# A change to a kernel

A Trainium2 kernel in raw Bass. Each change is traced through the code before it is run; then its result is given, and at the end why.

## The inputs

The reference program's inputs, by name, type and shape:

~~~text
L0_attn_h: float32 [2, 1024, 256]
L0_attn_Wq_c: float32 [256, 64]
L0_attn_Wq_up: float32 [64, 2048]
L0_attn_Wk: float32 [256, 128]
L0_attn_Wv: float32 [256, 128]
L0_attn_W_comp: float32 [4096, 128]
L0_attn_q_norm_w: float32 [128]
L0_attn_k_norm_w: float32 [128]
L0_attn_sink: float32 [16]
L0_attn_Wg: float32 [4, 512, 256]
L0_attn_Wo: float32 [1024, 256]
L0_ffn_weight: float32 [256, 256]
L0_ffn_bias: float32 [256]
~~~

## The kernel

This version passes the check below. Parts that the changes do not touch are left out, as marked.

~~~python
from contextlib import ExitStack
import concourse.bass as bass
import numpy as np
from concourse import mybir
BATCH, SEQ, HID = 2, 1024, 256
HEADS, D, QC = 16, 128, 64
BLK, WIN = 16, 64
ROPE = 64
GROUPS, INTER = 4, 256
CAP = 50.0
P = 128
NT = BATCH * SEQ // P
EARLY = 12
SPREAD = 2.0 ** 3.5
TPB = SEQ // P
NBLK = SEQ // BLK
PAIRS = HEADS // 2
KC = HID // P
VW = D + 1
SPAN = WIN + SEQ
SCALE = float(D) ** -0.5
TAB = 2 * ROPE
MASKED = -1e30
SUB = 8
CHUNKS = BATCH * TPB
# ... lines 26 to 39 left out
def build(nc, h, wqc, wqup, wk, wv, wcomp, qnw, knw, sink, wg, wo, fw, fb, rope_t, block_t, window_t, out):
    f32, bf16, i32 = mybir.dt.float32, mybir.dt.bfloat16, mybir.dt.int32
    f32r, f16 = mybir.dt.float32r, mybir.dt.float16
    ALU, ACT, AX = mybir.AluOpType, mybir.ActivationFunctionType, mybir.AxisListType
# ... lines 44 to 46 left out
    with ctx:
# ... lines 48 to 52 left out
        def sem(name):
            return ctx.enter_context(nc.semaphore(name))
        H = sb("H", [P, NT, HID])
        ident = sb("ident", [P, P])
        rope_s = sb("rope_s", [P, TPB, TAB])
# ... lines 58 to 60 left out
        wqup_p = sb("wqup_p", [P, 2, HEADS * D], f32r)
        xcT = sb("xcT", [P, NT * P], f32r)
        kT = sb("kT", [P, 2, BATCH * SPAN], f16)
        V = sb("V", [P, 2 * NT, VW])
# ... lines 65 to 68 left out
        CW = sb("CW", [P, CHUNKS, HID])
        wqc2 = over("wqc2", [P, 2, KC, 2, QC], f32r)
        wfT = sb("wfT", [P, KC, HID])
        fb_s = sb("fb_s", [P, HID])
        sinkb = sb("sinkb", [P, HEADS])
        e0, e1w, skp, skm = (sb(n, [P, HEADS]) for n in ("e0", "e1w", "skp", "skm"))
        e1 = sb("e1", [P, PAIRS])
        qw, kw, wqk = (sb(n, [P, 1]) for n in ("qw", "kw", "wqk"))
# ... lines 77 to 91 left out
        K = room_K[:, :].rearrange("p (t d) -> p t d", d=D)
# ... lines 93 to 95 left out
        sq = part(room_wg, 0, "p (a d) -> p a d", d=D)
        sqk = part(room_wgT, 0, "p (a d) -> p a d", d=D)
        rt1 = part(room_comp, 2048, "p (a d) -> p a d", HEADS * ROPE, d=ROPE)
        rt2 = part(room_comp, 3072, "p (a d) -> p a d", HEADS * ROPE, d=ROPE)
        wqup_s, rest = (CW[:, TPB * n:TPB * (n + 1), :].rearrange("p a n -> p (a n)") for n in range(2))
        fw_s = part(rest, 0, "p (k n) -> p k n", KC * HID, k=KC)
        wkv_s = part(rest, 512, "p (k n) -> p k n", KC * 2 * D, k=KC)
        wqc_s = part(rest, 1024, "p (k n) -> p k n", KC * QC, k=KC)
        ones = rest[:, 1280:1408]
        tables, window = rest[:, 1408:1408 + P + NBLK], rest[:, 1600:1664]
        fw_a, fw_b = (part(room_comp, 512 * n, "p (k n) -> p k n", KC * HID, k=KC) for n in range(2))
        E = part(room_comp, 0, "p (c a q) -> p c a q", c=2, q=WIN)
        Pm = part(room_wg, 0, "p (c a q) -> p c a q", c=2, q=WIN)
        ao = part(room_wg, 2048, "p (c a d) -> p c a d", c=2, d=D)
        qp = part(room_K, 0, "p (h a d) -> p h a d", h=2, d=D // 2).bitcast(f16)
        qT = part(room_h, 0, "p (h a q) -> p h a q", h=2, q=P // 2).bitcast(f16)
        Ec = part(room_h, 3072, "p (n a) -> p n a", HEADS * NBLK, a=HEADS)
        x1T = part(room_h, 2048, "p (k n) -> p k n", KC * P, k=KC)
# ... lines 114 to 116 left out
        PcT = part(room_wo, 1024, "p (a q) -> p a q", TPB * P, q=P)
        ssk = sb("ssk", [P, NT + 1])
# ... lines 119 to 123 left out
        nx, ny, nu, nt = (sb(n, [P, NT + 2]) for n in ("nx", "ny", "nu", "nt"))
        PS = ctx.enter_context(nc.psum_tensor("PS", [P, 8 * 512], f32))
        def bank(b, n=1):
            return PS[:, 512 * b:512 * (b + n)]
        s_h = [sem(f"s_h{g}") for g in range(4)]
        s_tab, s_blk, s_comp, s_wg, s_wo, s_wk, s_wqc, s_wq, s_small = (sem(n) for n in (
            "s_tab", "s_blk", "s_comp", "s_wg", "s_wo", "s_wk", "s_wqc", "s_wq", "s_small"))
        s_id = sem("s_id")
        s_ps = sem("s_ps")
        s_eva, s_evd = sem("s_eva"), sem("s_evd")
# ... lines 134 to 139 stand in the diff
        s_sm, s_e, s_keep = sem("s_sm"), sem("s_e"), sem("s_keep")
        s_cwa, s_cwd, s_cww, s_cwr = sem("s_cwa"), sem("s_cwd"), sem("s_cww"), sem("s_cwr")
        s_setp, s_sets, s_setd = sem("s_setp"), sem("s_sets"), sem("s_setd")
        p_q, p_sw, p_cs, p_o, p_qt, p_pv, p_ct, p_at, p_xt, p_f = (sem(n) for n in (
            "p_q", "p_sw", "p_cs", "p_o", "p_qt", "p_pv", "p_ct", "p_at", "p_xt", "p_f"))
        a_sq, a_tanh, a_es, a_ec, a_qt, a_ct, a_at, a_xt = (sem(n) for n in (
            "a_sq", "a_tanh", "a_es", "a_ec", "a_qt", "a_ct", "a_at", "a_xt"))
        d_nq, d_nl, g_rs = sem("d_nq"), sem("d_nl"), sem("g_rs")
        d_red, d_qn, d_rope, d_add, d_cmax, d_rc, d_ql, d_ao, d_al, d_fr, d_y = (sem(n) for n in (
            "d_red", "d_qn", "d_rope", "d_add", "d_cmax", "d_rc", "d_ql", "d_ao", "d_al", "d_fr", "d_y"))
        g_mask, g_cn, g_rl, g_x1, g_xb, g_out = (sem(n) for n in ("g_mask", "g_cn", "g_rl", "g_x1", "g_xb", "g_out"))
        s_out, s_qt = sem("s_out"), sem("s_qt")
        s_chain = sem("s_chain")
        def qbank(hf):
            return bank(2 * hf, 2)
        def ffn_bank(mid):
            return bank(7) if mid else bank(6)
        def wait(eng, s, value):
            if value > 0:
                eng.wait_ge(s, value)
        def groups(t):
            return t % TPB + 1
# ... lines 162 to 176 stand in the diff
            return qbank(hf).rearrange("p (a d) -> p a d", d=D)
        def key_parts(g):
            if g == 4:
# ... lines 180 to 199 stand in the diff
            for g in ours(mine, G_CW, 8):
                eng.wait_ge(s_ps, G_CW + g + 1)
                copy(staged[:, 2 * g:2 * g + 2, :], two(G_CW + g)).then_inc(s_cwd if mine else s_cwa, 1)
# ... lines 203 to 210 stand in the diff
                    eng.wait_ge(s_lo, at + g - first + 1)
                    return
            if G_WE <= g < G_CW:
                eng.wait_ge(s_wl, g - G_WE + 1)
                return
            if G_CW <= g < G_FT:
# ... lines 217 to 223 stand in the diff
            for i in range(-1, NT + 2):
                body(i, *(0 <= i + 1 - n < NT for n in range(4)))
        block_ctx = ctx.enter_context(nc.Block())
        @block_ctx.sync
# ... lines 228 to 241 stand in the diff
                    heads = slice(8 * hf, 8 * hf + 8)
                    sp.wait_ge(ready, 2 * t + hf + 1)
                    sp.dma_start(qT[:, n, heads, :], qp[:, n, heads, :].rearrange("p a d -> p (a d)"),
                                 transpose=True).then_inc(s_qt, 16)
            for i in range(-1, NT + 2):
                if i == 0:
                    sp.wait_ge(s_cwa, 5)
                    sp.wait_ge(s_cwd, 3)
                    sp.dma_start(cw_rows, staged.rearrange("p h c -> p (h c)")).then_inc(s_cww, 16)
                if i + 1 < NT:
                    queries(i + 1)
                if i == 0:
                    sp.wait_ge(s_cww, 16)
                    sp.dma_start(CW[:, :, :], cw_rows.rearrange("(g i) (h c) -> (i h) g c", i=SUB, h=HEADS)).then_inc(s_cwr, 16)
                if i >= 2:
                    sp.wait_ge(g_out, i - 1)
                    sp.dma_start(out_v[(i - 2) * P:(i - 1) * P, :], res[:, :]).then_inc(s_out, 16)
            sp.wait_ge(s_out, 16 * NT + 16)
        @block_ctx.tensor
        def _(pe):
# ... lines 262 to 285 stand in the diff
                        for n, (hp, wp) in enumerate(PARTS):
# ... lines 287 to 294 stand in the diff
                                            start=m == k == 0, stop=m == BLK - 1 and k == KC - 1)
            end(last)
            pe.wait_ge(s_wr, 2)
            for g in range(4):
                b = begin(G_XC + g)
                at = (g % 2) * 512
                for k in range(KC):
                    for n, (hp, wp) in enumerate(PARTS):
                        last = nc.tensor.matmul(b, wqc2[:, wp, k, :, :].rearrange("p r n -> p (r n)"),
# ... lines 304 to 309 stand in the diff
                for k in range(KC):
                    for f in range(2):
                        last = nc.tensor.transpose(b[:, (2 * k + f) * P:(2 * k + f + 1) * P],
                                                   wg_s[:, 2 * g + f, k * P:(k + 1) * P], ident[:, :])
                end(last)
            pe.wait_ge(s_kn, 1)
            for g in range(4):
                b = begin(G_KT + g)
                for t in range(4):
                    last = nc.tensor.transpose(b[:, t * P:(t + 1) * P], K[:, 4 * g + t, :], ident[:, :])
                end(last)
            b = begin(G_CKT)
            end(nc.tensor.transpose(b[:, 0:P], K[:, NT, :], ident[:, :]))
# ... lines 323 to 336 stand in the diff
                        for k in range(KC):
                            last = nc.tensor.matmul(b[:, f * HID:(f + 1) * HID], wgT[:, k, hd * P:(hd + 1) * P],
                                                    wo_s[:, (hd // GROUPS) * KC + k, :], start=k == 0, stop=k == KC - 1)
                    end(last)
            def ffn_weights():
                pe.wait_ge(s_fw, 1)
                b = begin(G_FT)
                for k in range(KC):
                    for o in range(KC):
                        last = nc.tensor.transpose(b[:, (2 * k + o) * P:(2 * k + o + 1) * P],
                                                   wfT[:, o, k * P:(k + 1) * P], ident[:, :])
                end(last)
            def value_weights():
# ... lines 350 to 356 stand in the diff
                            last = nc.tensor.matmul(b[:, f * HID:(f + 1) * HID], ckTv[:, kp, :], Weff[:, wp, 2 * g + f, :],
                                                    start=n == 0, stop=n == 2)
                    end(last)
# ... lines 360 to 374 stand in the diff
                    for k in range(KC):
                        last = nc.tensor.transpose(ffn_bank(mid)[:, HID + k * P:HID + (k + 1) * P],
                                                   x1[:, k * P:(k + 1) * P], ident[:, :])
                    last.then_inc(p_xt, 1)
                def feed_forward():
                    pe.wait_ge(a_xt, i - 1)
                    for k in range(KC):
                        last = nc.tensor.matmul(ffn_bank(mid)[:, HID:2 * HID], x1T[:, k, :], wfT[:, k, :],
                                                start=k == 0, stop=k == KC - 1)
                    last.then_inc(p_f, 1)
                if ffn and not mid:
                    feed_forward()
                if i == 0:
                    pe.wait_ge(s_lo, 10)
                    copied(pe, G_CW + 6)
                    copied(pe, G_CW + 7)
                    pe.wait_ge(s_sets, 1)
                    pe.wait_ge(s_setd, 2)
                if mid:
                    pe.wait_ge(s_qt, 64 * i + 64)
                    at = i * P + (i // TPB) * WIN
                    for u, b in enumerate((6, 4, 5, 6)):
                        wait(pe, *((d_ao, 2 * i), (d_al, 2 * i), (d_al, 2 * i), (a_tanh, 4 * i + 1))[u])
                        c, hf = divmod(u, 2)
                        for n, (kp, qp) in enumerate(PARTS):
                            last = nc.tensor.matmul(bank(b), kT[:, kp, at + c * WIN:at + c * WIN + P],
# ... lines 401 to 405 left out
                    first, n = (i // TPB) * NBLK, SUB * groups(i)
                    for hf in range(2):
                        pe.wait_ge(a_tanh, 4 * i + 2 + hf)
                        nc.tensor.matmul(bank(4 + hf)[:, 0:8 * n], level[:, :], below[:, 8 * hf:8 * hf + 8, NBLK - n:],
                                         start=True, stop=True)
                        for hd in range(8):
                            for kp, qp in PARTS:
                                last = nc.tensor.matmul(bank(4 + hf)[:, hd * n:hd * n + n - 1],
                                                        qT[:, qp, 8 * hf + hd, :], ckTs[:, kp, first:first + n - 1],
# ... lines 415 to 420 left out
                o = bank(7)[:, 0:HID]
                def project_blocks(start, chunks):
                    if 0 in chunks:
                        pe.wait_ge(a_ct, t + 1)
# ... lines 425 to 427 left out
                    for g in chunks:
                        rows = P - HEADS if g == end else P
                        last = nc.tensor.matmul(o, PcT[0:rows, g, :], CW[0:rows, TPB * (t // TPB) + g, :],
                                                start=start and g == 0, stop=not start and g == end)
                    return last
                if proj:
# ... lines 434 to 436 left out
                    wait(pe, d_y, t)
# ... lines 438 to 442 left out
                    pe.wait_ge(d_al, 2 * t + 2)
# ... lines 444 to 454 left out
                def values(c):
                    pe.wait_ge(g_mask, 2 * i + c + 1)
                    if c == 0:
                        pe.wait_ge(a_tanh, 4 * i + 4)
                    else:
                        pe.wait_ge(d_ao, 2 * i + 1)
                    for pr in (3, 4, 5, 0, 1, 2, 6, 7):
                        if c == 0 and pr in (0, 6):
                            pe.wait_ge(a_ec, 2 * i + 1 + pr // 6)
                        pv = bank((4, 6, 5)[pr // 3])[:, (pr % 3) * VW:(pr % 3 + 1) * VW]
                        last = nc.tensor.matmul(pv, Pm[:, c, 2 * pr:2 * pr + 2, :], V[:, 2 * i + c, :],
                                                start=True, stop=True)
                    last.then_inc(p_pv, 1)
                if mid:
                    values(0)
# ... lines 470 to 474 left out
                if mid:
                    values(1)
                def probs_T(n):
                    chunks = range(4 * n, min(4 * n + 4, groups(i)))
                    for g in chunks:
                        last = nc.tensor.transpose(bank(n)[:, (g % 4) * P:(g % 4 + 1) * P],
                                                   Ec[:, SUB * g:SUB * (g + 1), :], ident[:, :])
                    if groups(i) - 1 in chunks:
                        last.then_inc(p_ct, 1)
                def output_T(c):
                    pe.wait_ge(d_ao, 2 * i + c + 1)
                    for pr in range(PAIRS):
                        last = nc.tensor.transpose(bank((2, 4)[c], 2)[:, pr * P:(pr + 1) * P], ao[:, c, pr, :], ident[:, :])
# ... lines 488 to 494 left out
                    if front:
                        pe.wait_ge(d_ql, 2 * i + 4)
                    output_T(0)
                    output_T(1)
            all_steps(step)
        @block_ctx.scalar
        def _(act):
# ... lines 502 to 512 stand in the diff
                act.wait_ge(s_ps, g + 1)
                nc.scalar.mul(dst, src, scale).then_inc(s_eva, 1)
            act.wait_ge(s_wk, 32)
# ... lines 516 to 531 stand in the diff
            for g in range(4):
                act.wait_ge(s_ps, G_XC + g + 1)
                nc.scalar.activation(xcT[0:QC, g * 512:(g + 1) * 512], gbank(G_XC + g)[0:QC, :],
                                     ACT.Copy).then_inc(s_hi, 1)
            act.wait_ge(s_blk, 16)
# ... lines 537 to 543 stand in the diff
            nc.scalar.activation(e0[:, :], skm[:, :], ACT.Exp, scale=-1.0).then_inc(s_e, 1)
            nc.scalar.activation(e1w[:, :], skp[:, :], ACT.Exp).then_inc(s_e, 1)
            for g in range(5):
                act.wait_ge(s_ps, G_KT + g + 1)
                if g == 4:
                    act.wait_ge(s_setd, 1)
                nc.scalar.mul(*key_parts(g)[:2], wqk[:, 0:1]).then_inc(s_hi, 1)
            if by_scalar[G_FS]:
                evac(G_FS, fscale[:, :], gbank(G_FS)[:, 0:1], 1.0 / (HID * HID))
            def output_weights():
                for g in range(8):
                    act.wait_ge(s_ps, G_WE + g + 1)
                    nc.scalar.activation(Weff[:, 0, 2 * g:2 * g + 2, :], two(G_WE + g), ACT.Copy).then_inc(s_wh, 1)
            def step(i, front, mid, proj, ffn):
# ... lines 558 to 563 stand in the diff
                                             qbank(hf).rearrange("p (a d) -> p a d", d=D),
                                             ACT.Square).then_inc(a_sq, 1)
                if ffn:
                    act.wait_ge(p_xt, i - 1)
                    narrow(x1T[:, :, :], ffn_bank(mid)[:, HID:2 * HID].rearrange("p (k n) -> p k n", k=KC), a_xt)
                if i == -1:
                    output_weights()
                if mid:
                    for u, b in enumerate((6, 4, 5, 6)):
                        c, hf = divmod(u, 2)
                        if hf == 0:
                            wait(act, g_mask, 2 * i + c - 1)
                        act.wait_ge(p_sw, 4 * i + u + 1)
                        nc.scalar.activation(E[:, c, 8 * hf:8 * hf + 8, :], bank(b).rearrange("p (a q) -> p a q", q=WIN),
# ... lines 578 to 581 left out
                if mid:
                    if i == 0:
                        evac(G_FT, wfT[:, :, :], two(G_FT))
                    act.wait_ge(d_cmax, i + 1)
                    wait(act, p_ct, i)
                    n = SUB * groups(i)
                    for hd in range(HEADS):
                        last = nc.scalar.activation(Ec[:, 0:n, hd], bank(4 + hd // 8)[:, (hd % 8) * n:(hd % 8 + 1) * n], ACT.Exp,
                                                    bias=mn[:, hd:hd + 1], accum_out=sc[:, hd:hd + 1])
                        if hd % 8 == 7:
                            last.then_inc(a_ec, 1)
# ... lines 593 to 598 stand in the diff
                    value_weights(act, nc.scalar.copy, 0)
                if mid:
                    def output_T(c):
                        act.wait_ge(p_at, 2 * i + c + 1)
                        narrow(aoT[:, 0, :, :, c, :], bank((2, 4)[c], 2).rearrange("p (a r q) -> p a r q", r=2, q=WIN), a_at)
                    act.wait_ge(p_ct, i + 1)
                    n = groups(i)
                    narrow(PcT[:, 0:n, :], bank(0, 2)[:, 0:n * P].rearrange("p (a q) -> p a q", q=P), a_ct)
# ... lines 607 to 612 left out
        def _(dve):
            V_ = nc.vector
            since = [0]
            def link(ins):
                ins.then_inc(s_chain, 1)
                since[0] += 1
                dve.wait_ge(s_chain, since[0])
# ... lines 620 to 624 left out
            def rsqrt_part(n, x, yv, uv, tv):
# ... lines 626 to 628 left out
                elif n == 1:
                    chained(V_.tensor_scalar(yv.bitcast(i32), uv.bitcast(i32), -1.0, float(0x5F3759DF), ALU.mult, ALU.add))
                elif n in (2, 5):
                    chained(V_.tensor_tensor(uv, x, yv, ALU.mult))
                elif n == 3:
                    chained(V_.scalar_tensor_tensor(uv, uv, -0.5, yv, ALU.mult, ALU.mult))
                elif n == 4:
                    chained(V_.scalar_tensor_tensor(yv, uv, 1.5, yv, ALU.add, ALU.mult))
                elif n == 6:
                    chained(V_.tensor_tensor(uv, uv, yv, ALU.mult))
                elif n == 7:
                    chained(V_.tensor_scalar(tv, uv, 0.375, -1.25, ALU.mult, ALU.add))
                elif n == 8:
                    chained(V_.tensor_tensor(uv, uv, tv, ALU.mult))
                else:
                    chained(V_.scalar_tensor_tensor(yv, uv, 1.875, yv, ALU.add, ALU.mult))
# ... lines 645 to 648 left out
            def evac(g, dst, src, scale=None):
                dve.wait_ge(s_ps, g + 1)
                if scale is None:
                    V_.tensor_copy(dst, src).then_inc(s_evd, 1)
                else:
                    V_.tensor_scalar(dst, src, scale, None, ALU.mult).then_inc(s_evd, 1)
            V_.memset(ones[:, :], 1.0).then_inc(s_id, 1)
            windows = V[:, :, :].rearrange("p (b w) d -> p b w d", b=BATCH)
            V_.memset(windows[0:64, :, 1:, D], 1.0)
            V_.memset(windows[64:P, :, :, D], 1.0)
            V_.memset(windows[0:64, :, 0, :], 0.0)
            dve.wait_ge(s_wp, 1)
            V_.tensor_tensor(wkv[:, 1, :, :], wkv_s[:, :, :], wkv[:, 0, :, :].bitcast(f32), ALU.subtract).then_inc(s_wr, 1)
# ... lines 662 to 684 stand in the diff
            dve.wait_ge(s_tab, 32)
            for bt in range(BATCH):
# ... lines 687 to 696 stand in the diff
            V_.tensor_reduce(fsum[:, :], fw_s[:, :, :], AX.XY, ALU.add, apply_absolute_value=True).then_inc(s_fs, 1)
            link(V_.scalar_tensor_tensor(wqk[:, :], qw[:, :], SPREAD ** -0.5, kw[:, :], ALU.mult, ALU.mult))
            link(V_.tensor_scalar(skm[:, :], sinkb[:, :], 0.0, None, ALU.max))
            V_.tensor_tensor(skp[:, :], sinkb[:, :], skm[:, :], ALU.subtract).then_inc(s_sm, 1)
            for g in range(4):
                dve.wait_ge(s_hi, 6 + g)
                hi, src, lo = key_parts(g)
                V_.scalar_tensor_tensor(lo, src, wqk[:, 0:1], hi, ALU.mult, ALU.subtract).then_inc(s_lo, 1)
            dve.wait_ge(s_ps, G_CKT + 1)
            hi, src, lo = key_parts(4)
            link(V_.tensor_scalar(ckTv[:, 0, :], src, kw[:, 0:1], None, ALU.mult))
            V_.scalar_tensor_tensor(ckTv[:, 1, :], src, kw[:, 0:1], ckTv[:, 0, :].bitcast(f32), ALU.mult,
                                    ALU.subtract).then_inc(s_setd, 1)
            dve.wait_ge(s_hi, 10)
            V_.scalar_tensor_tensor(lo, src, wqk[:, 0:1], hi, ALU.mult, ALU.subtract).then_inc(s_lo, 1)
            if not by_scalar[G_FS]:
                evac(G_FS, fscale[:, :], gbank(G_FS)[:, 0:1], 1.0 / (HID * HID))
            copied(dve, G_FS)
            link(V_.tensor_scalar(fthr[:, :], fscale[:, :], 1e-10, 0.5, ALU.add, ALU.mult))
            link(V_.tensor_scalar(fthn[:, :], fthr[:, :], -1.0, None, ALU.mult))
            V_.tensor_scalar(fw_a[:, :, :], fw_s[:, :, :], fthr[:, 0:1], fscale[:, 0:1], ALU.is_gt, ALU.mult)
            link(V_.tensor_scalar(fw_b[:, :, :], fw_s[:, :, :], fthn[:, 0:1], fscale[:, 0:1], ALU.is_lt, ALU.mult))
            V_.tensor_tensor(wfT[:, :, :], fw_a[:, :, :], fw_b[:, :, :], ALU.subtract).then_inc(s_fw, 1)
# ... lines 720 to 724 left out
            left = sinkb
            for n in range(3):
                row = slice(32 * n + 32, 32 * n + 33)
                if n:
                    link(V_.tensor_copy(skh[:, n - 1, :], left[:, :]))
                    link(V_.tensor_tensor(skr[:, n - 1, :], left[:, :], skh[:, n - 1, :], ALU.subtract))
# ... lines 731 to 735 left out
            def weights_rest(*groups):
                for g in groups:
                    dve.wait_ge(s_wh, g + 1)
                    V_.tensor_tensor(Weff[:, 1, 2 * g:2 * g + 2, :], two(G_WE + g),
                                     Weff[:, 0, 2 * g:2 * g + 2, :].bitcast(f32), ALU.subtract).then_inc(s_wl, 1)
            NORM1, NORM2 = HEADS, HEADS + 1
            def step(i, front, mid, proj, ffn):
                first = i == -1
                t = i + 1
                if front:
                    for hf in range(2):
                        dve.wait_ge(a_sq, 2 * t + hf + 1)
                        V_.tensor_reduce(ssq[:, 8 * hf:8 * hf + 8], sq[:, 8 * hf:8 * hf + 8, :], AX.X, ALU.add).then_inc(d_red, 1)
                    dve.wait_ge(d_red, 2 * t + 2)
                    V_.tensor_scalar(nx[:, 0:HEADS], ssq[:, :], SPREAD / D, SPREAD * 1e-6, ALU.mult, ALU.add).then_inc(d_nq, 1)
                if ffn:
                    dve.wait_ge(p_f, i - 1)
                    dve.wait_ge(g_xb, i - 1)
                    wait(dve, g_out, i - 2)
                    V_.tensor_tensor(z[:, :], ffn_bank(mid)[:, HID:2 * HID], x1b, ALU.add).then_inc(d_fr, 1)
# ... lines 756 to 758 left out
                def rope_products(hf):
# ... lines 760 to 762 left out
                    V_.tensor_tensor(q_rope, q_rope, tab[:, :, 0:ROPE].to_broadcast([P, 8, ROPE]), ALU.mult).then_inc(d_rope, 1)
# ... lines 764 to 767 left out
                if mid:
                    dve.wait_ge(p_cs, i + 1)
                    wait(dve, a_ec, 2 * i)
# ... lines 771 to 784 left out
                if front:
                    dve.wait_ge(g_rs, t + 1)
                    for hf in range(2):
                        heads = slice(8 * hf, 8 * hf + 8)
                        dve.wait_ge(d_add, 2 * t + hf + 1)
                        V_.tensor_tensor(by_head(hf), by_head(hf),
                                         ny[:, heads].unsqueeze(2).to_broadcast([P, 8, D]), ALU.mult).then_inc(d_qn, 1)
                if first:
                    weights_rest(5, 6, 7)
                def divide(c):
# ... lines 795 to 801 left out
                    if c == 0:
                        dve.wait_ge(a_ec, 2 * i + 2)
                        wait(dve, g_cn, i)
# ... lines 805 to 807 left out
                    wait(dve, p_at, 2 * i + c - 1)
# ... lines 809 to 814 left out
                def output_rest(c):
                    dve.wait_ge(a_at, 2 * i + c + 1)
                    V_.tensor_tensor(aoT[:, 1, :, :, c, :], bank((2, 4)[c], 2).rearrange("p (a r q) -> p a r q", r=2, q=WIN),
                                     aoT[:, 0, :, :, c, :].bitcast(f32), ALU.subtract).then_inc(d_al, 1)
                def query_rest(hf):
                    heads = slice(8 * hf, 8 * hf + 8)
                    dve.wait_ge(a_qt, 2 * i + 3 + hf)
                    wait(dve, s_qt, 64 * i + 48 + 16 * hf)
                    V_.tensor_tensor(qp[:, 1, heads, :], by_head(hf), qp[:, 0, heads, :], ALU.subtract).then_inc(d_ql, 1)
# ... lines 824 to 828 left out
                if proj:
                    dve.wait_ge(p_o, i)
                    wait(dve, g_x1, i - 1)
                    V_.tensor_tensor(y[:, :], bank(7)[:, 0:HID], H[:, i - 1, :], ALU.add).then_inc(d_y, 1)
                    dve.wait_ge(d_y, i)
                    chained(V_.bn_stats(bns[:, 0, :], y[:, :]))
                if proj or ffn:
# ... lines 836 to 840 left out
                    V_.tensor_scalar(nx[:, HEADS + sets.start:HEADS + sets.stop], mv[:, sets, 1], 1e-5, None,
                                     ALU.add).then_inc(d_nl, 1)
# ... lines 843 to 849 left out
        @block_ctx.gpsimd
        def _(pool):
            G = nc.gpsimd
            G.memset(ident[:, :], 0.0).then_inc(s_setp, 1)
            for bt in range(BATCH):
                last = G.memset(kT[:, :, bt * SPAN:bt * SPAN + WIN], 0.0)
            last.then_inc(s_setp, 1)
# ... lines 857 to 862 stand in the diff
                t = slice(bt * TPB, bt * TPB + TPB)
# ... lines 864 to 870 stand in the diff
            def step(i, front, mid, proj, ffn):
                t = i + 1
                def mask(c):
                    if i == c == 0:
                        pool.wait_ge(s_keep, 1)
                    pool.wait_ge(a_es, 2 * i + c + 1)
                    if c == 0 and front:
                        pool.wait_ge(d_red, 2 * t + 2)
                    wait(pool, p_pv, 2 * i + c - 1)
                    G.tensor_tensor(Pm[:, c, :, :], E[:, c, :, :], keep[:, :, :], ALU.mult).then_inc(g_mask, 1)
                if i == -1:
                    pool.wait_ge(s_setd, 2)
                if front:
                    pool.wait_ge(d_nq, t + 1)
                    G.tensor_tensor(ny[:, 0:HEADS], nx[:, 0:HEADS], nu[:, 0:HEADS], ALU.pow).then_inc(g_rs, 1)
                if mid:
                    mask(0)
                if mid:
                    mask(1)
                    pool.wait_ge(d_rc, i + 1)
                    wait(pool, p_ct, i)
                    n = SUB * groups(i) - 1
                    G.tensor_tensor(Ec[:, 0:n, :], Ec[:, 0:n, :], rc[:, :].unsqueeze(1).to_broadcast([P, n, HEADS]),
                                    ALU.mult).then_inc(g_cn, 1)
                if proj or ffn:
                    both = slice(HEADS if proj else HEADS + 1, HEADS + 2 if ffn else HEADS + 1)
                    pool.wait_ge(d_nl, i)
                    G.tensor_tensor(ny[:, both], nx[:, both], nu[:, both], ALU.pow).then_inc(g_rl, 1)
                    pool.wait_ge(g_rl, i)
                if proj:
                    wait(pool, p_xt, i - 1)
                    G.tensor_scalar(x1[:, :], y[:, :], mv[:, 0, 0:1], ny[:, HEADS:HEADS + 1], ALU.subtract,
                                    ALU.mult).then_inc(g_x1, 1)
                    pool.wait_ge(g_x1, i)
                    wait(pool, d_fr, i - 1)
                    G.tensor_tensor(x1b, x1[:, :], fb_s[:, :], ALU.add).then_inc(g_xb, 1)
                if ffn:
                    pool.wait_ge(s_out, 16 * i - 16)
                    G.tensor_scalar(res[:, :], z[:, :], mv[:, 1, 0:1], ny[:, HEADS + 1:HEADS + 2], ALU.subtract,
                                    ALU.mult).then_inc(g_out, 1)
# ... lines 911 to 928 left out
~~~

## The check

Each version is built for the chip and then run in the instruction-level simulator with its race detector on. The run must end, and the outputs must be finite and agree with the reference within bounds. A version can fail by a data race, a semaphore race, a deadlock, NaN or inf, wrong values, a read of memory that it has not written, or a refusal by the build. The simulator fills memory that was never written with NaN and refuses most reads of bytes that still belong to an earlier tile.

## Change 1, to the kernel above

~~~diff
--- before.py
+++ after.py
@@ -134,6 +134,7 @@
         s_hi, s_lo = sem("s_hi"), sem("s_lo")
         s_wh, s_wl = sem("s_wh"), sem("s_wl")
         s_hh, s_hl, s_wp, s_wr = sem("s_hh"), sem("s_hl"), sem("s_wp"), sem("s_wr")
+        s_kva, s_kvd, s_hp, s_ss = sem("s_kva"), sem("s_kvd"), sem("s_hp"), sem("s_ss")
         s_sq, s_ks, s_kr, s_kn = (sem(n) for n in (
             "s_sq", "s_ks", "s_kr", "s_kn"))
         s_fs, s_fw = sem("s_fs"), sem("s_fw")
@@ -162,15 +163,21 @@
         def scores(t):
             return PS[:, 2048:3072].rearrange("p (b x) -> p b x", b=2)[:, :, 0:8 * SUB * groups(t)].rearrange(
                 "p b (a n) -> p b a n", a=8)
-        NAMES = ("H", 8), ("KV", 8), ("CK", 1), ("XC", 4), ("WG", 8), ("KT", 4), ("CKT", 1), ("FS", 1), \
-            ("WE", 8), ("CW", 8), ("FT", 1)
-        starts = dict(zip((n for n, _ in NAMES), np.cumsum([0] + [c for _, c in NAMES]).tolist()))
-        G_H, G_KV, G_CK, G_XC, G_WG, G_KT, G_CKT, G_FS, G_WE, G_CW, G_FT = starts.values()
+        order = [("H", n) for n in range(4)]
+        for n in (0, 2, 4, 6):
+            order += [("KV", n), ("KV", n + 1)] + [("H", n + 4 + m) for m in range(2) if n < 4]
+        G_H, G_KV = ([order.index((name, n)) for n in range(8)] for name in ("H", "KV"))
+        NAMES = ("CK", 1), ("XC", 4), ("WG", 8), ("KT", 4), ("CKT", 1), ("FS", 1), ("WE", 8), ("CW", 8), ("FT", 1)
+        starts = dict(zip((n for n, _ in NAMES), np.cumsum([16] + [c for _, c in NAMES]).tolist()))
+        G_CK, G_XC, G_WG, G_KT, G_CKT, G_FS, G_WE, G_CW, G_FT = starts.values()
         by_scalar = [g % 2 == 0 or G_WG <= g < G_WG + 8 if g < G_CW else g - G_CW not in (2, 4, 6) for g in range(G_FT + 1)]
+        by_scalar[G_CK] = True
         def gbank(g):
-            return bank(7 if g == G_FT else 4 + (g - G_WE) % 4 if g >= G_WE else g % 8)
+            return bank(7 if g == G_FT else 4 + (g - G_WG) % 4 if g >= G_WG else g % 8)
         def ours(mine, start, n):
             return [g for g in range(n) if by_scalar[start + g] != bool(mine)]
+        def before_in_bank(g):
+            return g - 8 if g < G_WG else g - 4 if g >= G_WG + 4 else max(x for x in range(G_WG) if x % 8 == 4 + g - G_WG)
         def two(g):
             return gbank(g).rearrange("p (k n) -> p k n", k=2)
         def by_head(hf):
@@ -180,20 +187,17 @@
                 return ckTs[:, 0, :], gbank(G_CKT)[:, 0:P], ckTs[:, 1, :]
             at = (g // 2) * SPAN + WIN + (g % 2) * 512
             return kT[:, 0, at:at + 512], gbank(G_KT + g), kT[:, 1, at:at + 512]
-        def keys_values(eng, copy, signal, mine):
-            for g in ours(mine, G_KV, 8):
-                eng.wait_ge(s_ps, G_KV + g + 1)
-                t, kv = 2 * g, gbank(G_KV + g).rearrange("p (t x d) -> p x t d", t=2, x=2)
-                w = V[:, :, 0:D].rearrange("p (t c) d -> p c t d", c=2)
-                n = 1 if (t + 2) % TPB == 0 else 2
-                copy(K[:, t:t + 2, :], kv[:, 0, :, :])
-                copy(w[:, 1, t:t + 2, :], kv[:, 1, :, :])
-                copy(w[64:P, 0, t:t + 2, :], kv[0:64, 1, :, :])
-                copy(w[0:64, 0, t + 1:t + 1 + n, :], kv[64:P, 1, 0:n, :]).then_inc(signal, 1)
+        def keys_values(eng, copy, signal, g):
+            eng.wait_ge(s_ps, G_KV[g] + 1)
+            t, kv = 2 * g, gbank(G_KV[g]).rearrange("p (t x d) -> p x t d", t=2, x=2)
+            w = V[:, :, 0:D].rearrange("p (t c) d -> p c t d", c=2)
+            n = 1 if (t + 2) % TPB == 0 else 2
+            copy(K[:, t:t + 2, :], kv[:, 0, :, :])
+            copy(w[:, 1, t:t + 2, :], kv[:, 1, :, :])
+            copy(w[64:P, 0, t:t + 2, :], kv[0:64, 1, :, :])
+            copy(w[0:64, 0, t + 1:t + 1 + n, :], kv[64:P, 1, 0:n, :]).then_inc(signal, 1)
         def by_block(g):
             return hB[:, :, :, 16 * g:16 * g + 16].rearrange("p k m n -> p k n m")
-        def from_tokens(g):
-            return gbank(G_H + g).rearrange("p (k n m) -> p k n m", k=KC, m=BLK)
         def tokens(part, g):
             return hT[part][:, :, g // 4, (g % 4) * 256:(g % 4) * 256 + 256]
         def value_weights(eng, copy, mine):
@@ -203,8 +207,12 @@
         def copied(eng, g):
             if g < 0:
                 return
-            if g < G_KV:
-                eng.wait_ge(s_hl, g + 1)
+            if g in G_H:
+                eng.wait_ge(s_hl, G_H.index(g) + 1)
+                return
+            if g in G_KV:
+                n = G_KV.index(g)
+                eng.wait_ge(s_kvd if n % 2 else s_kva, n // 2 + 1)
                 return
             for first, n, at in ((G_XC, 4, 1), (G_KT, 5, 5)):
                 if first <= g < first + n:
@@ -217,7 +225,7 @@
                 eng.wait_ge(s_cwa if by_scalar[g] else s_cwd,
                             sum(by_scalar[x] == by_scalar[g] for x in range(G_CW, g + 1)))
                 return
-            before = [x for x in range(G_KV, g + 1) if not (G_WE <= x < G_FT or G_XC <= x < G_XC + 4 or G_KT <= x < G_KT + 5)]
+            before = [x for x in range(G_CK, g + 1) if not (G_WE <= x < G_FT or G_XC <= x < G_XC + 4 or G_KT <= x < G_KT + 5)]
             eng.wait_ge(s_eva if by_scalar[g] else s_evd, sum(by_scalar[x] == by_scalar[g] for x in before))
         PARTS = ((0, 0), (1, 0), (0, 1))
         def all_steps(body):
@@ -228,14 +236,19 @@
         def _(sp):
             for g in range(4):
                 sp.dma_start(H[:, 4 * g:4 * g + 4, :], h_v[:, 4 * g:4 * g + 4, :]).then_inc(s_h[g], 16)
+            sp.dma_start(qw[:, :], qnw.rearrange("(p a) -> p a", a=1)).then_inc(s_small, 16)
+            sp.dma_start(kw[:, :], knw.rearrange("(p a) -> p a", a=1)).then_inc(s_small, 16)
             sp.dma_start(wcomp_s[:, :, :], wcomp.rearrange("(m p) d -> p m d", p=P)).then_inc(s_comp, 16)
-            sp.dma_start(rope_s[:, :, :], rope_t).then_inc(s_tab, 16)
             for r in range(2):
                 sp.dma_start(wqup_s[r * QC:(r + 1) * QC, :], wqup).then_inc(s_wq, 16)
+            sp.dma_start(rope_s[:, :, :], rope_t).then_inc(s_tab, 16)
             sp.dma_start(wg_s[:, :, :], wg.rearrange("g (f p) i -> p (g f) i", p=P)).then_inc(s_wg, 16)
             sp.dma_start(wo_s[:, :, :], wo.rearrange("(k p) n -> p k n", p=P)).then_inc(s_wo, 16)
             sp.dma_start(fw_s[:, :, :], fw.rearrange("(k p) n -> p k n", p=P)).then_inc(s_small, 16)
             sp.dma_start(window, window_t).then_inc(s_tab, 16)
+            sp.dma_start(tables, block_t).then_inc(s_blk, 16)
+            sp.dma_start(sinkb[:, :], sink.partition_broadcast(P)).then_inc(s_small, 16)
+            sp.dma_start(fb_s[:, :], fb.partition_broadcast(P)).then_inc(s_small, 16)
             def queries(t):
                 wait(sp, p_cs, t)
                 for n, hf, ready in ((0, 0, a_qt), (0, 1, a_qt), (1, 0, d_ql), (1, 1, d_ql)):
@@ -262,24 +275,25 @@
             made = [0]
             def begin(g):
                 assert g == made[0]
-                if g < G_WE:
-                    copied(pe, g - 8)
+                copied(pe, before_in_bank(g))
                 return gbank(g)
             def end(ins):
                 ins.then_inc(s_ps, 1)
                 made[0] += 1
             pe.wait_ge(s_id, 2)
-            for g in range(8):
+            for n in range(12):
+                nc.tensor.transpose(bank(7)[:, 0:P], ident[:, :], ident[:, :])
+            def tokens_T(g):
                 pe.wait_ge(s_h[g // 2], 16)
-                b = begin(G_H + g)
+                b = begin(G_H[g])
                 for k in range(KC):
                     for t in range(2):
                         last = nc.tensor.transpose(b[:, (2 * k + t) * P:(2 * k + t + 1) * P],
                                                    H[:, 2 * g + t, k * P:(k + 1) * P], ident[:, :])
                 end(last)
-            pe.wait_ge(s_wr, 1)
-            for g in range(8):
-                b = begin(G_KV + g)
+            def keys_values_of(g):
+                b = begin(G_KV[g])
+                pe.wait_ge(s_hl, g + 1)
                 for t in (2 * g, 2 * g + 1):
                     at = (t % TPB) * P
                     for k in range(KC):
@@ -287,8 +301,16 @@
                             last = nc.tensor.matmul(b[:, (t % 2) * 2 * D:(t % 2 + 1) * 2 * D], hT[hp][:, k, t // TPB, at:at + P],
                                                     wkv[:, wp, k, :], start=k == n == 0, stop=k == KC - 1 and n == 2)
                 end(last)
+            for name, g in order:
+                if name == "H":
+                    tokens_T(g)
+                else:
+                    if g == 0:
+                        pe.wait_ge(s_wr, 1)
+                    keys_values_of(g)
             b = begin(G_CK)
             pe.wait_ge(s_comp, 16)
+            pe.wait_ge(s_hp, 8)
             for m in range(BLK):
                 for k in range(KC):
                     last = nc.tensor.matmul(b[:, 0:D], hB[:, k, m, :], wcomp_s[:, KC * m + k, :],
@@ -304,6 +326,19 @@
                                                 hT[hp][:, k, g // 2, at:at + 512],
                                                 start=k == n == 0, stop=k == KC - 1 and n == 2)
                 end(last)
+            def queries(t):
+                for hf in range(2):
+                    wait(pe, *((d_al, 2 * t - 3) if hf else (a_ct, t - 1)))
+                    for n in (2 * hf, 2 * hf + 1):
+                        for w in range(2):
+                            last = nc.tensor.matmul(qbank(hf)[:, (n % 2) * 512:(n % 2 + 1) * 512], xcT[:, t * P:(t + 1) * P],
+                                                    wqup_p[:, w, n * 512:(n + 1) * 512], start=w == 0, stop=w == 1)
+                    last.then_inc(p_q, 1)
+            for g in range(G_WG - 8, G_WG):
+                if g % 8 < 4:
+                    copied(pe, g)
+            pe.wait_ge(s_lo, 5)
+            queries(0)
             pe.wait_ge(s_wg, 16)
             for g in range(8):
                 b = begin(G_WG + g)
@@ -323,14 +358,10 @@
             pe.wait_ge(s_fs, 1)
             b = begin(G_FS)
             end(nc.tensor.matmul(b[:, 0:1], ones[:, :], fsum[:, :], start=True, stop=True))
-            for g in range(G_WE - 8, G_WE):
-                copied(pe, g)
             def output_weights():
                 pe.wait_ge(s_wo, 16)
                 for g in range(8):
                     copied(pe, G_WG + g)
-                    if g >= 4:
-                        copied(pe, G_WE + g - 4)
                     b = begin(G_WE + g)
                     for f in range(2):
                         hd = 2 * g + f
@@ -350,7 +381,6 @@
                 pe.wait_ge(s_setd, 1)
                 for g in range(8):
                     copied(pe, G_WE + g)
-                    copied(pe, G_CW + g - 4)
                     b = begin(G_CW + g)
                     for f in range(2):
                         for n, (kp, wp) in enumerate(PARTS):
@@ -360,15 +390,8 @@
             def step(i, front, mid, proj, ffn):
                 if front:
                     t = i + 1
-                    if t == 0:
-                        pe.wait_ge(s_lo, 5)
-                    for hf in range(2):
-                        wait(pe, *((d_al, 2 * t - 3) if hf else (a_ct, t - 1)))
-                        for n in (2 * hf, 2 * hf + 1):
-                            for w in range(2):
-                                last = nc.tensor.matmul(qbank(hf)[:, (n % 2) * 512:(n % 2 + 1) * 512], xcT[:, t * P:(t + 1) * P],
-                                                        wqup_p[:, w, n * 512:(n + 1) * 512], start=w == 0, stop=w == 1)
-                        last.then_inc(p_q, 1)
+                    if t:
+                        queries(t)
                 if ffn:
                     pe.wait_ge(g_x1, i - 1)
                     wait(pe, d_fr, i - 2)
@@ -502,11 +525,6 @@
             for n, w in enumerate((wk, wv)):
                 act.dma_start(wkv_s[:, :, n * D:(n + 1) * D], w.rearrange("(k p) n -> p k n", p=P)).then_inc(s_wk, 16)
             act.dma_start(wqc_s[:, :, :], wqc.rearrange("(k p) n -> p k n", p=P)).then_inc(s_wqc, 16)
-            act.dma_start(qw[:, :], qnw.rearrange("(p a) -> p a", a=1)).then_inc(s_small, 16)
-            act.dma_start(kw[:, :], knw.rearrange("(p a) -> p a", a=1)).then_inc(s_small, 16)
-            act.dma_start(sinkb[:, :], sink.partition_broadcast(P)).then_inc(s_small, 16)
-            act.dma_start(fb_s[:, :], fb.partition_broadcast(P)).then_inc(s_small, 16)
-            act.dma_start(tables, block_t).then_inc(s_blk, 16)
             def narrow(dst, src, s):
                 nc.scalar.activation(dst, src, ACT.Copy).then_inc(s, 1)
             def evac(g, dst, src, scale=1.0):
@@ -516,16 +534,16 @@
             nc.scalar.activation(wkv[:, 0, :, :], wkv_s[:, :, :], ACT.Copy).then_inc(s_wp, 1)
             act.wait_ge(s_wqc, 16)
             nc.scalar.activation(wqc2[:, 0, :, :, :], wqc_s.unsqueeze(2).to_broadcast([P, KC, 2, QC]), ACT.Copy).then_inc(s_wp, 1)
-            for g in range(8):
-                act.wait_ge(s_ps, G_H + g + 1)
-                if g % 2 == 0:
-                    nc.scalar.copy(by_block(g), from_tokens(g))
-                nc.scalar.activation(tokens(0, g), two(G_H + g), ACT.Copy).then_inc(s_hh, 1)
-            keys_values(act, nc.scalar.copy, s_eva, 0)
+            for name, g in order:
+                if name == "H":
+                    act.wait_ge(s_ps, G_H[g] + 1)
+                    nc.scalar.activation(tokens(0, g), two(G_H[g]), ACT.Copy).then_inc(s_hh, 1)
+                elif g % 2 == 0:
+                    keys_values(act, nc.scalar.copy, s_kva, g)
             act.wait_ge(s_wq, 32)
             nc.scalar.activation(wqup_p[:, 0, :], wqup_s[:, :], ACT.Copy).then_inc(s_hi, 1)
             for g in range(6, 8):
-                copied(act, G_KV + g)
+                copied(act, G_KV[g])
             nc.scalar.activation(sqk, K[:, 0:NT, :], ACT.Square).then_inc(s_sq, 1)
             if by_scalar[G_CK]:
                 evac(G_CK, K[:, NT, :], gbank(G_CK)[:, 0:D])
@@ -537,7 +555,7 @@
             nc.scalar.activation(level[:, :], tables[:, 0:P], ACT.Copy).then_inc(s_sets, 1)
             nc.scalar.activation(below, tables[:, P:].unsqueeze(1).to_broadcast([P, HEADS, NBLK]),
                                  ACT.Copy).then_inc(s_sets, 1)
-            act.wait_ge(s_ks, 1)
+            act.wait_ge(s_ss, 1)
             for g in range(8):
                 evac(G_WG + g, wgT[:, :, 2 * g * P:2 * g * P + 256], two(G_WG + g))
             act.wait_ge(s_sm, 1)
@@ -558,6 +576,8 @@
                 if front:
                     for hf in range(2):
                         act.wait_ge(p_q, 2 * i + 3 + hf)
+                        if i == -1:
+                            act.wait_ge(s_ps, G_WG + 8)
                         wait(act, d_red, 2 * i + 2)
                         wait(act, p_pv, 2 * i)
                         nc.scalar.activation(sq[:, 8 * hf:8 * hf + 8, :],
@@ -593,6 +613,8 @@
                 if front:
                     for hf in range(2):
                         act.wait_ge(d_qn, 2 * i + 3 + hf)
+                        if i == -1:
+                            act.wait_ge(s_ps, G_CKT + 1)
                         wait(act, s_qt, 64 * i + 16 + 16 * hf)
                         narrow(qp[:, 0, 8 * hf:8 * hf + 8, :], by_head(hf), a_qt)
                 if i == -1:
@@ -662,23 +684,27 @@
             dve.wait_ge(s_wp, 2)
             V_.tensor_tensor(wqc2[:, 1, :, :, :], wqc_s.unsqueeze(2).to_broadcast([P, KC, 2, QC]), wqc2[:, 0, :, :, :].bitcast(f32),
                              ALU.subtract).then_inc(s_wr, 1)
-            for g in range(8):
-                dve.wait_ge(s_hh, g + 1)
-                if g % 2:
-                    V_.tensor_copy(by_block(g), from_tokens(g))
-                V_.tensor_tensor(tokens(1, g), two(G_H + g), tokens(0, g).bitcast(f32), ALU.subtract).then_inc(s_hl, 1)
-            keys_values(dve, V_.tensor_copy, s_evd, 1)
+            for name, g in order:
+                if name == "H":
+                    dve.wait_ge(s_hh, g + 1)
+                    V_.tensor_tensor(tokens(1, g), two(G_H[g]), tokens(0, g).bitcast(f32), ALU.subtract).then_inc(s_hl, 1)
+                elif g % 2:
+                    keys_values(dve, V_.tensor_copy, s_kvd, g)
             dve.wait_ge(s_sq, 1)
-            link(V_.tensor_reduce(ssk[:, 0:NT], sqk, AX.X, ALU.add))
-            dve.wait_ge(s_hi, 1)
-            V_.tensor_tensor(wqup_p[:, 1, :], wqup_s[:, :], wqup_p[:, 0, :].bitcast(f32), ALU.subtract).then_inc(s_lo, 1)
+            V_.tensor_reduce(ssk[:, 0:NT], sqk, AX.X, ALU.add).then_inc(s_ss, 1)
             if not by_scalar[G_CK]:
                 evac(G_CK, K[:, NT, :], gbank(G_CK)[:, 0:D])
             copied(dve, G_CK)
-            link(V_.tensor_tensor(sqk[:, 0, :], K[:, NT, :], K[:, NT, :], ALU.mult))
-            link(V_.tensor_reduce(ssk[:, NT:], sqk[:, 0:1, :], AX.X, ALU.add))
+            link(V_.tensor_tensor(rt1[:, 0:2, :], K[:, NT:, :].rearrange("p t (a d) -> p (t a) d", a=2),
+                                  K[:, NT:, :].rearrange("p t (a d) -> p (t a) d", a=2), ALU.mult))
+            dve.wait_ge(s_ss, 1)
+            link(V_.tensor_reduce(ssk[:, NT:], rt1[:, 0:2, :], AX.XY, ALU.add))
             link(V_.tensor_scalar(nx[:, 0:NT + 1], ssk[:, :], 1.0 / D, 1e-6, ALU.mult, ALU.add))
             rsqrt(*(v[:, 0:NT + 1] for v in (nx, ny, nu, nt)))
+            for g in range(4):
+                dve.wait_ge(s_hi, g + 2)
+                V_.tensor_tensor(xcT[QC:P, g * 512:(g + 1) * 512], gbank(G_XC + g)[0:QC, :],
+                                 xcT[0:QC, g * 512:(g + 1) * 512].bitcast(f32), ALU.subtract).then_inc(s_lo, 1)
             V_.tensor_tensor(K[:, :, :], K[:, :, :], ny[:, 0:NT + 1].unsqueeze(2).to_broadcast([P, NT + 1, D]),
                              ALU.mult).then_inc(s_ks, 1)
             dve.wait_ge(s_ks, 1)
@@ -687,10 +713,6 @@
                 t = slice(bt * TPB, bt * TPB + TPB)
                 chained(V_.tensor_tensor(rt1[:, t, :], K[:, t, 0:ROPE], rope_s[:, :, 0:ROPE], ALU.mult))
             after_link()
-            for g in range(4):
-                dve.wait_ge(s_hi, g + 2)
-                V_.tensor_tensor(xcT[QC:P, g * 512:(g + 1) * 512], gbank(G_XC + g)[0:QC, :],
-                                 xcT[0:QC, g * 512:(g + 1) * 512].bitcast(f32), ALU.subtract).then_inc(s_lo, 1)
             dve.wait_ge(s_kr, 1)
             V_.tensor_tensor(K[:, 0:NT, 0:ROPE], rt1[:, :, :], rt2[:, :, :], ALU.add).then_inc(s_kn, 1)
             dve.wait_ge(s_small, 80)
@@ -857,6 +879,12 @@
             pool.wait_ge(s_setp, 2)
             G.affine_select(out=ident[:, :], in_=ident[:, :], compare_op=ALU.not_equal, fill=1.0,
                             base=0, pattern=[[-1, P]], channel_multiplier=1).then_inc(s_id, 1)
+            for g in range(8):
+                pool.wait_ge(s_hl, g + 1)
+                G.tensor_tensor(by_block(g), *(tokens(n, g).bitcast(f32).rearrange("p k (n m) -> p k n m", m=BLK) for n in range(2)),
+                                ALU.add).then_inc(s_hp, 1)
+            pool.wait_ge(s_hi, 1)
+            G.tensor_tensor(wqup_p[:, 1, :], wqup_s[:, :], wqup_p[:, 0, :].bitcast(f32), ALU.subtract).then_inc(s_lo, 1)
             pool.wait_ge(s_tab, 32)
             pool.wait_ge(s_ks, 1)
             for bt in range(BATCH):
@@ -864,7 +892,7 @@
                 G.tensor_tensor(rt2[:, t, 0:32], K[:, t, 32:64], rope_s[:, :, 96:128], ALU.mult)
                 last = G.tensor_tensor(rt2[:, t, 32:64], K[:, t, 0:32], rope_s[:, :, 64:96], ALU.mult)
             last.then_inc(s_kr, 1)
-            pool.wait_ge(s_ps, G_KV + 8)
+            pool.wait_ge(s_ps, G_KV[7] + 1)
             pool.wait_ge(s_e, 1)
             G.tensor_tensor(keep[:, :, :], window.unsqueeze(1).to_broadcast([P, HEADS, WIN]),
                             e0[:, :].unsqueeze(2).to_broadcast([P, HEADS, WIN]), ALU.mult).then_inc(s_keep, 1)
~~~

### Trace

1. Hunks in order.
- New semaphores s_kva, s_kvd, s_hp, s_ss.
- `order` interleaves H and KV groups. gbank sends everything from G_WG on to banks 4-7. before_in_bank is new.
- keys_values handles one group; from_tokens goes.
- copied() gets H and KV branches, and the s_eva/s_evd count starts at G_CK.
- The small loads move from the scalar queue to sync.
- PE: twelve warm-up transposes into bank 7, the interleaved loop, a wait on s_hp 8, and queries(0) hoisted before WG. Waits in the WE and CW loops go.
- Scalar: interleaved loop; s_ss replaces s_ks before wgT; two step -1 waits on s_ps.
- DVE: interleaved loop; the wqup low part leaves; the CK square goes to rt1; the XC low parts move before the K multiply.
- GpSimd: builds hB with s_hp, then makes the wqup low part with s_lo.

2. Numbering. `order` gives H0-3, KV0, KV1, H4, H5, KV2, KV3, H6, H7, KV4-7. So G_H = 0,1,2,3,6,7,10,11 and G_KV = 4,5,8,9,12-15. Then CK 16, XC 17-20, WG 21-28, KT 29-32, CKT 33, FS 34, WE 35-42, CW 43-50, FT 51. `assert g == made[0]` holds along the PE order.

3. Does each bank get freed before reuse? Below 21 the bank is g%8 and the predecessor g-8. Group 8 waits for H0 (s_hl 1); group 12 for KV0 (s_kva 1); 13 for KV1 (s_kvd 1); 14 for H4 (s_hl 5); 16 for KV2 (s_kva 2); 20 for KV4 (s_kva 3). WG 21-24 use banks 4-7, with predecessors 20, 13, 14, 15. Group 25 waits for 21: `before` holds 16 and 21, so s_eva 2, and the scalar engine does increment it for CK first. CKT 33 waits for KT 29 (s_lo 6). FS 34 waits for 30, WE 37 for 33 (s_lo 10), WE 38 for FS (s_eva 10 = CK, eight WG, FS). These counts fit.

4. FT is special: it sits in bank 7, while g-4 = 47 sits in bank 6. Bank 7's last user is CW 48. At step 0 `copied(pe, G_CW + 6)` asks s_cwd 3 and `copied(pe, G_CW + 7)` asks s_cwa 5, which cover CW 47 and 48. The call of ffn_weights stands in a line left out, so its place cannot be confirmed. The swa scores in banks 6, 4, 5 come after those two waits.

5. Does the interleave close a cycle? KV0 needs s_hl 1 and s_wr 1. DVE makes both wr parts before its loop, from scalar's two s_wp. Scalar and DVE walk the same `order` as PE; scalar's even KV and DVE's odd KV wait only on s_ps of earlier PE work. CK needs s_hp 8, from GpSimd, from s_hl 8, from DVE after H7 (entry 11). H7's bank waits for H3 only. No cycle. queries(0) needs s_lo 5: the wqup part waits on s_hi 1, given by scalar before CK, and the XC parts need s_hi 2-5 and DVE's rsqrt. No cycle there either.

6. hB now comes from SBUF: hi plus lo, both bitcast to f32, viewed as [p, k, 16, 16] against by_block's [p, k, n, m]. GpSimd touches no PSUM. The PE's `pe.wait_ge(s_hp, 8)` precedes every hB read, and GpSimd alone increments s_hp. Closed.

7. The CK square: `rt1[:, 0:2, :]` is in room_comp, where wcomp_s probably lies. `copied(dve, G_CK)` orders it after the CK matmuls. K[:, NT:] of [P,1,128] becomes [P,2,64], which matches, and AX.XY reduces it to one column. sqk is then read only by the first reduce, which signals s_ss, and scalar's wgT write waits on s_ss. Closed.

8. Room reuse of the hoisted query. `sq` lies in room_wg, read by the WG transposes; `act.wait_ge(s_ps, G_WG + 8)` is 29, the last WG. `qp` lies in room_K; `act.wait_ge(s_ps, G_CKT + 1)` is 34, after the last K transpose. Banks 0-3 held CK 16 and XC 17-19, and the PE loop over 13..20 with `g % 8 < 4` calls copied on exactly these four.

9. What do those copied calls wait on? For XC the first entry is `(G_XC, 4, 1)` with `eng.wait_ge(s_lo, at + g - first + 1)`: group 17 asks s_lo 2, 18 asks 3, 19 asks 4. Before the change all five first increments of s_lo came from DVE, the wqup part first, so value 2 meant XC0 alone.

10. Now increment one comes from GpSimd: `G.tensor_tensor(wqup_p[:, 1, :], ... ).then_inc(s_lo, 1)`. The XC four still come from DVE. Is there an order between them? GpSimd waits s_hl 1-8, then s_hi 1. DVE's XC waits s_hi 2-5, which is scalar's signal, plus s_ss and its own chain. PE reaches XC after s_hp 8, which precedes GpSimd's wqup operation and says nothing about its end. The next GpSimd signal after it is s_kr, which DVE awaits only after the XC parts. So no printed wait orders the wqup increment against the XC increments. The Trainium skill's overview says that engines run in parallel and synchronize only through semaphores.

11. Hence `s_lo >= 2` can be met by {wqup, XC0} or by {XC0, XC1}; 3 and 4 likewise. Could an earlier PE wait already contain the wqup increment? PE's earlier waits are s_id, s_h, s_hl, s_wr, s_kva/s_kvd, s_comp, s_hp, s_eva; none follows the wqup product. The ambiguity stands.

12. Does it harm the data? If GpSimd is late, value 2 implies XC0 and XC1, which is stronger. If it is early, XC0 is done. `pe.wait_ge(s_lo, 5)` needs all five, because KT's low parts depend on KT transposes that PE issues later. So values would be right and no access is unordered; the fault is in the semaphore alone, and the check counts a wait that different increments can meet.

13. Other shared semaphores, briefly. s_small has five DMAs and is awaited at 80, the full sum. s_tab 32, s_wq 32 and s_id 2 are full sums. s_kva and s_kvd each have one engine. Of the semaphores looked at here, only s_lo mixes engines with partial waits. The warm-up transposes into bank 7 precede H7 group work on the same engine, and ident is ready by s_id 2.

14. Forecast: the bank, room and cycle checks close on the printed lines, apart from FT's unseen call site. The fault met first is s_lo, incremented by GpSimd and DVE without order while PE waits for 2, 3 and 4. That is present on every schedule as an ambiguity, so the race detector should report a semaphore race.

Verdict before the run: it fails with a semaphore race (chance of passing: 8 in 100).

### Result

The version failed with a semaphore race.

~~~text
SemaphoreRace: PE (I-485) waits for semaphore $118 s_lo >= 2, which can be met by Pool (I-6059) (incremented it to 1), DVE (I-4784) (incremented it to 2) and also by DVE (I-4784) (incremented it to 2), DVE (I-4786) (incremented it to 3): on hardware the wait may pass after either.
~~~

## Trying a fix

Steps 10 and 11 found it. PE (I-485) waits for s_lo >= 2, and Pool (I-6059), whose operation is the wqup low part, is unordered with DVE (I-4784) and (I-4786), the first two XC parts. A repair must order Pool's increment before DVE's first; one DVE wait does so and keeps every threshold.

~~~diff
--- before.py
+++ after.py
@@ -702,4 +702,5 @@
             link(V_.tensor_scalar(nx[:, 0:NT + 1], ssk[:, :], 1.0 / D, 1e-6, ALU.mult, ALU.add))
             rsqrt(*(v[:, 0:NT + 1] for v in (nx, ny, nu, nt)))
+            dve.wait_ge(s_lo, 1)
             for g in range(4):
                 dve.wait_ge(s_hi, g + 2)
~~~

Only Pool can raise s_lo to 1 now, since all DVE increments follow the new wait. Values 2 to 5 then mean wqup plus XC0 to XC3 in DVE order, and 6 to 10 keep their meaning. Pool needs s_hl 8 and s_hi 1, both signalled without DVE passing this wait, so no cycle appears. The remaining risk is a second fault that the first message hid, such as a room overlap in lines left out. Chance of passing: 82 in 100.

The patched version passed the check.

The pass confirms that the wait gives each `s_lo` count one meaning, with no deadlock in that check; the patched version was not run on a chip. It cures the fault but adds more order than the data need: XC0 to XC3 and the K multiply behind them now follow Pool's subtraction, so the overlap of the two engines there is given up. The try's sentence that a repair must order Pool's increment before DVE's first is too strong. Pool's part could signal a semaphore of its own, which the PE awaits before `queries(0)`, with every `s_lo` threshold that counts Pool's increment lowered by one.

## Why change 1 failed

For a wait for at least a count, an increment that the wait did not count is safe when it is ordered after the wait, or after the increments that the wait counted; it races when it is ordered after neither and the wait could be met with it in place of one of them. In the passing kernel DVE issued all five first increments on one queue, wqup first, so each count had one meaning.

The message says that on hardware the wait may pass after either. Either set includes XC0, the part that this wait guards, since DVE is strict FIFO. By the code a chip would likely get right values; not run.

The trace in hindsight. Steps 9 to 11 decided it: the offsets, and two engines that no printed wait orders. Step 12's finding that values stay right also holds against the code.

Step 13 names the wrong group where it says that the warm-up transposes into bank 7 "precede H7 group work"; the order is true, but H7 does not use that bank: `G_H` is 0, 1, 2, 3, 6, 7, 10, 11, so bank 7 is first taken by group 7, which is H5, while H7 is group 11 in bank 3. The safety claim is unaffected.

Step 4 left FT's call site open and step 7 guessed where `wcomp_s` lies. The patched version's pass shows no simulator fault from either; it does not show the chip's behaviour.

To carry over. When an instruction moves to another engine but keeps its `then_inc`, list every other incrementer of that semaphore and every wait below the full count. Check that every increment that such a wait does not count is ordered after the wait, or after the increments that it counts.
